# A change to a kernel

A Trainium2 kernel in raw Bass. Each change is traced through the code before it is run; then its result is given, and at the end why.

## The inputs

From the reference program:

~~~python
kernel_name = 'mk_seq_postln_d1_jaxref_r8_e1e9b4'
~~~

The reference program's inputs, by name, type and shape:

~~~text
L0_attn_hidden_states: float32 [4, 1024, 256]
L0_attn_wq: float32 [256, 256]
L0_attn_wk: float32 [256, 64]
L0_attn_wv: float32 [256, 64]
L0_attn_wo: float32 [256, 256]
L0_ffn_gate_w: int32 [1024, 256]
L0_ffn_gate_scale: float32 [1024]
L0_ffn_up_w: int32 [1024, 256]
L0_ffn_up_scale: float32 [1024]
L0_ffn_down_w: int32 [256, 1024]
L0_ffn_down_scale: float32 [256]
~~~

## The kernel

This version passes the check below. Parts that the changes do not touch are left out, as marked.

~~~python
from contextlib import ExitStack
import concourse.bass as bass
from concourse import mybir
B, S, E = 4, 1024, 256
T = B * S
H, HKV, D = 16, 4, 16
G = H // HKV
I = 1024
ZERO_POINT = 128.0
EPS = 1e-5
P = 128
CH = 512
KE = E // P
KI = I // P
HALF = D // 2
PAIRS = B * HKV // 2
UNITS = 2
QH = S // CH
KT = S // P
COMBOS = 3
GROUPS = 2
GROUP = P // GROUPS
ROWS = COMBOS * D
Q_PART, K_PART = (0, 0, 1), (0, 1, 0)
# ... lines 25 to 30 left out
BANKS = 3
# ... lines 32 to 34 left out
HALVES = UNITS * QH
STORES = 16 * (G + 1)
QK = 3
PARTS = (2, 4, 7)
LAG = 2
TT = CH // P
# ... lines 41 to 46 left out
def layer(nc, x, xT, wq, wk, wv, wo, gate_w, gate_scale, up_w, up_scale, down_w, down_scale,
          cos, sin_q, sin_k, identity, out):
    ctx = ExitStack()
    with ctx:
        def sb(name, shape, dt=fp32, scope=ctx):
            return scope.enter_context(nc.sbuf_tensor(name, shape, dt))
        def sem(name):
            return ctx.enter_context(nc.semaphore(name))
        q_parts = nc.dram_tensor("q_parts", (2, PAIRS, UNITS, G * D, S), fp32).ap()
        k_parts = nc.dram_tensor("k_parts", (2, B * HKV, D, S + CH), fp32).ap()
        sums_d = nc.dram_tensor("sums_d", (UNITS * G, S), fp32).ap()
        inv_d = nc.dram_tensor("inv_d", (UNITS * G, S), fp32).ap()
        v_all = sb("v_all", [P, B * HKV, KT, 2 * D])
        attn = sb("attn", [P, PAIRS, S])
        wo_sb = sb("wo_sb", [P, KE, E])
        wo_h, wo_l = sb("wo_h", [P, KE, E], f32r), sb("wo_l", [P, KE, E], f32r)
        ident = sb("ident", [P, P])
# ... lines 64 to 84 left out
        inv_rows = sb("inv_rows", [P, S])
# ... lines 86 to 92 left out
        rstd = sb("rstd", [P, TT])
        minus_mean, offset = sb("minus_mean", [P, TT]), sb("offset", [P, TT])
        attn_l = [sb(f"attn_l{c}", [P, KE, CH], f32r) for c in range(2)]
# ... lines 96 to 108 left out
        attn_h = [sb(f"attn_h{c}", [P, KE, CH], f32r, three) for c in range(2)]
        x_res = [sb(f"x_res{c}", [P, TT, E], fp32, three) for c in range(2)]
        x1T_h, x1T_l = [sb("x1T_h0", [P, KE, CH], f32r, three)], [sb("x1T_l0", [P, KE, CH], f32r, three)]
        x1 = [sb(f"x1_{c}", [P, TT, E], fp32, three) for c in range(2)]
# ... lines 113 to 124 left out
        pair_bank = [ctx.enter_context(nc.psum_tensor(f"pair_bank{c}", [P, 2, CH], fp32)) for c in range(2)]
        ring_bank = [ctx.enter_context(nc.psum_tensor(f"ring_bank{c}", [P, CH], fp32)) for c in range(BANKS)]
# ... lines 127 to 129 left out
        weights_loaded = sem("weights_loaded")
# ... lines 131 to 138 left out
        kmax_loaded = [sem(f"kmax_loaded{s}") for s in range(UNITS)]
        kv_loaded = [sem(f"kv_loaded{s}") for s in range(UNITS)]
# ... lines 141 to 146 left out
        attn_stored = [sem(f"attn_stored{c}") for c in range(QH)]
        sums_loaded, inv_ready, inv_stored, inv_loaded, norm_done = (sem(n) for n in ("sums_loaded", "inv_ready", "inv_stored", "inv_loaded", "norm_done"))
        raw_loaded, w_cast, w_high, w_split = sem("raw_loaded"), sem("w_cast"), sem("w_high"), sem("w_split")
        low_ready, low_loaded, any_low_ready, use_low_ready = sem("low_ready"), sem("low_loaded"), sem("any_low_ready"), sem("use_low_ready")
        wo_h_ready, wo_split, attn_h_ready = sem("wo_h_ready"), sem("wo_split"), sem("attn_h_ready")
        attn_in_ready, res_loaded = sem("attn_in_ready"), [sem(f"res_loaded{c}") for c in range(2)]
        wo_ready, res_added, stats_ready, mv_ready = sem("wo_ready"), sem("res_added"), sem("stats_ready"), sem("mv_ready")
        offset_ready, offset2_ready = sem("offset_ready"), sem("offset2_ready")
        eps_added, rstd_ready, x1_ready = sem("eps_added"), sem("rstd_ready"), sem("x1_ready")
        x1T_ready, x1T_h_ready, x1T_l_ready = sem("x1T_ready"), sem("x1T_h_ready"), sem("x1T_l_ready")
        gu_ready, silu_ready, hid_ready, hid_h_ready, hid_l_ready = sem("gu_ready"), sem("silu_ready"), sem("hid_ready"), sem("hid_h_ready"), sem("hid_l_ready")
        down_ready, scaled, sum_ready = sem("down_ready"), sem("scaled"), sem("sum_ready")
        stats2_ready, mv2_ready, eps2_added, rstd2_ready, y_ready = sem("stats2_ready"), sem("mv2_ready"), sem("eps2_added"), sem("rstd2_ready"), sem("y_ready")
        out_stored = [sem(f"out_stored{c}") for c in range(2)]
# ... lines 161 to 178 left out
        def taken(pos):
            part = by_act[:pos + 1]
            return (above_ready, sum(part)) if by_act[pos] else (ring_used, len(part) - sum(part))
        def taken_through(key):
            pos = places[key]
            return ring_used, pos + 1 - sum(by_act[:pos + 1])
# ... lines 185 to 197 left out
        def _(sp):
            def load_q(pair, k):
                s, qh = k // QH, k % QH
                for r in range(GROUPS):
                    for combo in range(COMBOS):
                        src = q_parts[Q_PART[combo], pair, s].rearrange("(j r) t -> r j t", r=D)
                        row = r * GROUP + combo * D
                        sp.dma_start(q_sb[k][row:row + D].bitcast(fp32), src[:, 2 * r:2 * r + 2, qh * CH:(qh + 1) * CH]).then_inc(q_loaded[k], 16)
            def load_k(dst, pair, s, done):
                for r in range(GROUPS):
                    for combo in range(COMBOS):
                        row = r * GROUP + combo * D
                        part = k_parts[K_PART[combo], 2 * pair + s]
                        sp.dma_start(dst[s][row:row + D].bitcast(fp32), part if dst is k_max else part[:, 0:S]).then_inc(done[s], 16)
            def load_kv(pair, s):
                load_k(k_sb, pair, s, kv_loaded)
            def load_x(b, c):
                sp.dma_start(x_in[c][:], xT_v[:, :, bass.ds(b * S + c * CH, CH)]).then_inc(x_loaded[c], 16)
# ... lines 216 to 221 left out
            for dst, src in ((ident, identity), (wo_sb, wo.rearrange("(k p) n -> p k n", p=P)), (gate_s, gate_scale),
                             (up_s, up_scale), (down_s, down_scale)):
                sp.dma_start(dst[:], src).then_inc(weights_loaded, 16)
            def projections(b, first, last):
                if last:
# ... lines 227 to 236 left out
                    load_q(0, QH)
                for c in range(2):
                    cols = slice(c * CH, (c + 1) * CH)
                    if not last:
                        sp.wait_ge(proj_ready, 8 * b + 4 * c + 4)
                        load_x(b + 1, c)
                    for j in range(QK):
                        slot = QK * c + j
                        for part, buf, ready, count in ((0, high, hi_ready, 2 * QK * b + slot + 1), (1, low, lo_ready[j], 2 * b + c + 1)):
                            sp.wait_ge(ready, count)
                            if j < 2:
                                dst = q_parts[part, bass.ds(2 * b, 2)].rearrange("q s (j r) t -> (q s j) r t", r=D)
                                sp.dma_start(dst[:, j * HALF:(j + 1) * HALF, cols], buf[slot][:].bitcast(fp32)).then_inc(stored[slot], 16)
                            else:
                                dst = k_parts[part, bass.ds(HKV * b, HKV)]
# ... lines 252 to 255 left out
            def store_gap(b):
                for part, buf, ready in ((0, gap_h, gap_h_ready), (1, gap_l, gap_l_ready)):
                    sp.wait_ge(ready, b + 1)
                    dst = k_parts[part, bass.ds(HKV * b, HKV)]
                    for half in range(2):
                        sp.dma_start(dst[:, half * HALF:(half + 1) * HALF, S:S + CH], buf[half * 32:half * 32 + 32, :].bitcast(fp32)).then_inc(gap_stored, 16)
            each(B, projections)
            for slot in range(2 * QK):
                sp.wait_ge(stored[slot], stores(slot) * B)
            sp.wait_ge(gap_stored, 64 * B)
            sp.wait_ge(v_used, 2 * B)
            def store_pv(pair, k):
                s, qh = k // QH, k % QH
                cols = slice(qh * CH, (qh + 1) * CH)
                sp.wait_ge(pv_copied, HALVES * pair + k + 1)
                for j in range(G):
                    rows = slice(s * 64 + j * D, s * 64 + (j + 1) * D)
                    sp.dma_start(attn[rows, pair, cols], pv_sb[qh][32 * j:32 * j + D, :]).then_inc(attn_stored[qh], 16)
                sp.dma_start(sums_d[s * G:(s + 1) * G, cols], pv_sb[qh][D::2 * D, :]).then_inc(attn_stored[qh], 16)
            def load_sums(pair):
                for c in range(QH):
                    sp.wait_ge(attn_stored[c], 2 * STORES * pair + 2 * STORES)
                sp.dma_start(sums[:], sums_d.rearrange("h (i u) -> (h i) u", u=PER)).then_inc(sums_loaded, 16)
            def spread_inverses(pair):
                sp.wait_ge(inv_ready, pair + 1)
                if not (isinstance(pair, int) and pair == 0):
                    sp.wait_ge(norm_done, pair)
                sp.dma_start(inv_d.rearrange("h (i u) -> (h i) u", u=PER), inv_sums[:]).then_inc(inv_stored, 16)
                sp.wait_ge(inv_stored, 16 * pair + 16)
                for h in range(UNITS * G):
                    sp.dma_start(inv_rows[h * D:(h + 1) * D, :], inv_d[h:h + 1].broadcast_to([D, S])).then_inc(inv_loaded, 16)
            def load_shift(pair, k, split):
                sp.wait_ge(*split)
                for r in range(GROUPS):
                    heads = G // GROUPS * QT
# ... lines 291 to 294 left out
            load_shift(0, 0, taken_through((0, "split")))
            def attention(p, first, last):
                for k in range(HALVES):
                    n = HALVES * p + k
                    if not (first and k == 0):
                        if not last or k == 0:
# ... lines 301 to 303 left out
                    elif not last:
                        load_q(p + 1, k - 1)
                    if k == 0:
                        if not last:
                            sp.wait_ge(*taken_through((n + 1, MAXES - 1)))
# ... lines 309 to 312 left out
                    if k == QH and not last:
                        sp.wait_ge(pv_done, 8 * n)
                        load_kv(p + 1, 0)
                        sp.wait_ge(*taken_through((n + 1, MAXES - 1)))
# ... lines 317 to 323 left out
                    if k == QH and last:
                        sp.wait_ge(w_split, 6)
                        for c in range(2):
                            sp.dma_start(x_res[c][:], x_v[c]).then_inc(res_loaded[c], 16)
                    if k == 1 and not first:
                        spread_inverses(p - 1)
                    if k == HALVES - 1 and last:
                        sp.wait_ge(low_ready, 3)
                        sp.dma_start(low_row[:].rearrange("o (p n) -> o p n", n=3), low_max[:]).then_inc(low_loaded, 16)
                    if k < HALVES - 1:
                        load_shift(p, k + 1, taken_through((n + 1, "split")))
                    elif not last:
                        load_shift(p + 1, 0, taken_through((n + 1, "split")))
            each(PAIRS, attention)
            store_pv(PAIRS - 1, HALVES - 1)
            load_sums(PAIRS - 1)
            spread_inverses(PAIRS - 1)
            def store_y(m, c, count):
                sp.wait_ge(y_ready, count)
                sp.dma_start(out_v[m], y[c][:]).then_inc(out_stored[c], 16)
            def ffn(b, first, last):
                for c in range(2):
                    m = 2 * b + c
# ... lines 347 to 356 stand in the diff
        def _(pool):
            pool.memset(v_all[:, :, :, D:2 * D], 1.0).then_inc(memsets, 1)
            pool.memset(neg_half[:], -0.5).then_inc(memsets, 1)
            pool.wait_ge(memsets, 2)
            for s in range(UNITS):
                for r in range(GROUPS):
                    upper = slice(r * GROUP + GROUP // 2, (r + 1) * GROUP)
# ... lines 364 to 370 left out
            def low_part(n, slot, j, guard):
# ... lines 372 to 376 left out
                pool.tensor_tensor(low[slot][0:rows], src[0:rows], high[slot][0:rows].bitcast(fp32), ALU.subtract).then_inc(lo_ready[j], 1)
            def projections(b, first, last):
                for c in range(2):
                    for j in range(QK):
# ... lines 381 to 389 left out
                        pool.tensor_tensor(dst[0:rows], by_cos[slot % 2][0:rows], by_sin[slot % 2][0:rows],
                                           ALU.add if j else ALU.subtract).then_inc(rot_ready, 1)
# ... lines 392 to 399 left out
            each(B, projections)
            low_part(2 * QK * B - 1, 2 * QK - 1, QK - 1, None)
            for slot in range(2 * QK):
                pool.wait_ge(stored[slot], stores(slot) * B)
            pool.wait_ge(gap_stored, 64 * B)
            pool.wait_ge(v_used, 2 * B)
            for n, (w, w_h, w_l) in enumerate(((gate_w, gate_h, gate_l), (up_w, up_h, up_l), (down_w, down_h, down_l))):
                flat_h, flat_l = (t[:].rearrange("p k n -> p (k n)") for t in (w_h, w_l))
                rows = w.shape[0] // 2
                for half in range(2):
# ... lines 410 to 413 left out
                    pool.dma_start(w_raw[:].rearrange("p (k n) -> p k n", n=w.shape[1]),
                                   w[half * rows:(half + 1) * rows].rearrange("(k p) n -> p k n", p=P)).then_inc(raw_loaded, 16)
                    pool.wait_ge(raw_loaded, 16 * (i + 1))
                    if i:
                        pool.wait_ge(w_split, i)
                    pool.tensor_scalar(w_f[:], w_raw[:], -ZERO_POINT, None, ALU.add).then_inc(w_cast, 1)
                    pool.wait_ge(w_cast, i + 1)
# ... lines 421 to 426 stand in the diff
                pool.wait_ge(inv_loaded, 16 * UNITS * G * (p + 1))
                pool.tensor_tensor(attn[:, p, :], attn[:, p, :], inv_rows[:], ALU.mult).then_inc(norm_done, 1)
            def bring_attn(m, c, k):
# ... lines 430 to 436 stand in the diff
            def rsqrt(m, ve, r, mm, off, added, done, used, off_done):
                pool.wait_ge(added, 2 * m + 2)
                if m:
                    pool.wait_ge(used, TT * m)
                pool.tensor_tensor(r[:], ve[:], neg_half[:], ALU.pow).then_inc(done, 1)
                pool.wait_ge(done, m + 1)
                pool.tensor_tensor(off[:], mm[:], r[:], ALU.mult).then_inc(off_done, 1)
            def rsqrt1(m):
                rsqrt(m, var_eps, rstd, minus_mean, offset, eps_added, rstd_ready, x1_ready, offset_ready)
            def rsqrt2(m):
                rsqrt(m, var_eps2, rstd2, minus_mean2, offset2, eps2_added, rstd2_ready, y_ready, offset2_ready)
            normalize(0, True, False)
            for pair in range(1, PAIRS - 1):
                if pair == PAIRS - 2:
                    for c in range(2):
                        for k in range(KE):
                            bring_attn(c, c, k)
                normalize(pair, False, False)
            rsqrt1(0)
            def ffn(b, first, last):
                for c in range(2):
                    m = 2 * b + c
                    for it in range(KI):
                        n = KI * m + it
# ... lines 461 to 474 stand in the diff
        def _(dve):
            dve.wait_ge(consts_loaded, 16 * 3)
            def projections(b, first, last):
                for c in range(2):
                    cols = slice(c * CH, (c + 1) * CH)
                    for j in range(QK):
# ... lines 481 to 484 left out
                        if j < 2:
# ... lines 486 to 488 left out
                            dve.tensor_tensor(by_cos[slot][:], pair_bank[c][:, j, :], cos_sb[:, cols], ALU.mult).then_inc(parts_ready, 1)
                            dve.tensor_tensor(by_sin[slot][:], pair_bank[c][:, 1 - j, :], sinq_sb[:, cols], ALU.mult).then_inc(parts_ready, 1)
                        else:
                            rows, mid = HKV * D, HKV * HALF
                            src = ring_bank[c][0:rows, :]
                            dve.wait_ge(proj_ready, 8 * b + 4 * c + 3)
                            dve.wait_ge(rot_ready, n - 1)
                            dve.tensor_tensor(by_cos[slot][0:rows], src, cos_sb[0:rows, cols], ALU.mult).then_inc(parts_ready, 1)
                            dve.tensor_tensor(by_sin[slot][0:mid], src[mid:rows], sink_sb[mid:rows, cols], ALU.mult).then_inc(parts_ready, 1)
                            dve.tensor_tensor(by_sin[slot][mid:rows], src[0:mid], sink_sb[0:mid, cols], ALU.mult).then_inc(parts_ready, 1)
                        if j == QK - 1:
# ... lines 500 to 502 left out
                            dve.tensor_tensor(low[QK * c][:], rotated[0][:], high[QK * c][:].bitcast(fp32), ALU.subtract).then_inc(lo_ready[0], 1)
            def key_gap(b):
# ... lines 505 to 507 left out
                dve.tensor_tensor(gap[:], rotated_k[0][0:HKV * D], rotated_k[1][0:HKV * D], ALU.subtract).then_inc(gap_ready, 1)
                dve.wait_ge(gap_h_ready, b + 1)
                dve.tensor_tensor(gap_l[:], gap[:], gap_h[:].bitcast(fp32), ALU.subtract).then_inc(gap_l_ready, 1)
            each(B, projections)
            key_gap(B - 1)
# ... lines 513 to 515 left out
            def entry(key):
                dve.wait_ge(ring_ready, places[key] + 1)
                return ring_bank[places[key] % BANKS]
            def take_max(half, e):
# ... lines 520 to 525 left out
                col = ((GROUPS * r + i) * QT + qt) * QH + kind
                if paired(half, t, r):
                    sem_above, count = taken(places[half, e - GROUPS])
                    dve.wait_ge(sem_above, count)
                    buf = above[(count - 1) % 2]
                    dve.tensor_tensor_reduce(out=buf[:], in0=bank[:], in1=buf[:], scale=1.0, scalar=-3.0e38, op0=ALU.add, op1=ALU.max,
# ... lines 532 to 534 left out
            def row_maxima(half):
                dve.wait_ge(*taken_through((half, MAXES - 1)))
                dve.tensor_reduce(row_max[half % 2][:], block_max[half % 2][:].rearrange("p (r k) -> p r k", k=QH), AX.X, ALU.max).then_inc(row_max_ready, 1)
            def split_shift(bank, half, index, guard):
                if guard is not None:
                    dve.wait_ge(*guard)
                dve.tensor_copy(shift[half % 2][:, 0, :], bank[0:G * QT, 0:P]).then_inc(shift_h_ready, 1)
                dve.wait_ge(shift_h_ready, index + 1)
                dve.tensor_tensor(shift[half % 2][:, 1, :], bank[0:G * QT, 0:P], shift[half % 2][:, 0, :].bitcast(fp32), ALU.subtract).then_inc(ring_used, 1)
            for half in range(2):
                for e in range(MAXES):
                    if (half, e) == (1, EARLY):
                        split_shift(entry((0, "split")), 0, 0, None)
                    take_max(half, e)
                row_maxima(half)
            def attention(p, first, last):
                for k in range(HALVES):
                    n = HALVES * p + k
                    more = not (last and k >= HALVES - 2)
                    nxt = not (last and k == HALVES - 1)
# ... lines 555 to 557 left out
                    if nxt:
                        guard = None if first and k == 0 else (shift_loaded[(k - 1) % HALVES], SHIFTS * (p + (1 if k else 0)))
                        split_shift(entry((n + 1, "split")), k + 1, n + 1, guard)
# ... lines 561 to 571 left out
            each(PAIRS, attention)
            dve.wait_ge(w_split, 6)
            for n, w_l in enumerate((gate_l, up_l, down_l)):
                dve.tensor_reduce(low_max[:, n:n + 1], w_l[:].bitcast(fp32), AX.XY, ALU.max, apply_absolute_value=True).then_inc(low_ready, 1)
            dve.wait_ge(weights_loaded, 16 * 5)
            def bn_stats(src, st, ready):
                for t in range(TT):
                    dve.bn_stats(st[:, t, :], src[:, t, :]).then_inc(ready, 1)
            def bn_aggregate(m, st, st_ready, mv, ready, ve, mm, used, added):
                dve.wait_ge(st_ready, TT * m + TT)
                dve.memset(wait_carrier[:], 0.0)
                for t in range(TT):
                    dve.bn_aggr(mv[:, t, :], st[:, t, :]).then_inc(ready, 1)
                dve.wait_ge(ready, TT * m + TT)
                if m:
                    dve.wait_ge(used, m)
                dve.tensor_scalar(mm[:], mv[:, :, 0], -1.0, None, ALU.mult).then_inc(added, 1)
                dve.tensor_scalar(ve[:], mv[:, :, 1], EPS, None, ALU.add).then_inc(added, 1)
            def add_residual(m, c):
                dve.wait_ge(res_loaded[c], 8 * (m - c) + 16)
                for h in range(2):
                    dve.wait_ge(wo_ready, 2 * m + h + 1)
                    part = x_res[c][:, 2 * h:2 * h + 2, :].rearrange("p t e -> p (t e)")
                    dve.tensor_tensor(part, ring_bank[h][:], part, ALU.add).then_inc(res_added, 1)
            def norm1_stats(m, c):
                dve.wait_ge(res_added, 2 * m + 2)
                bn_stats(x_res[c], stats, stats_ready)
            def norm1_aggregate(m):
                bn_aggregate(m, stats, stats_ready, mean_var, mv_ready, var_eps, minus_mean, offset_ready, eps_added)
            def split_x1T(m, c):
                for k in range(KE):
                    dve.wait_ge(x1T_h_ready, 2 * m + k + 1)
                    dve.tensor_tensor(x1T_l[c][:, k, :], ring_bank[k][:], x1T_h[c][:, k, :].bitcast(fp32), ALU.subtract).then_inc(x1T_l_ready, 1)
            def scale_down(m, c, fresh, count):
                if not fresh:
                    dve.wait_ge(out_stored[c], count)
                for t in range(TT):
                    dve.wait_ge(down_ready, 2 * m + t // 2 + 1)
                    dve.tensor_tensor(y[c][:, t, :], sum_bank[t // 2][:, (t % 2) * E:(t % 2 + 1) * E], down_s[:], ALU.mult).then_inc(scaled, 1)
            def add_x1(m, c):
                flat = y[c][:].rearrange("p t e -> p (t e)")
                dve.wait_ge(scaled, TT * m + TT)
                dve.tensor_tensor(flat, flat, x1[c][:].rearrange("p t e -> p (t e)"), ALU.add).then_inc(sum_ready, 1)
            def norm2_stats(m, c):
                dve.wait_ge(sum_ready, m + 1)
# ... lines 617 to 625 stand in the diff
            dve.wait_ge(low_loaded, 16)
# ... lines 627 to 633 stand in the diff
                    prev = not (first and c == 0)
# ... lines 635 to 640 stand in the diff
                        dve.scalar_tensor_tensor(out=hid[it % 2][:], in0=pair_bank[it % 2][:, 1, :], scalar=up_s[:, it:it + 1], in1=silu[it % 2][:],
# ... lines 642 to 666 stand in the diff
            norm2_stats(2 * B - 1, 1)
            norm2_aggregate(2 * B - 1)
        @block.scalar
        def _(act):
            def projections(b, first, last):
                for c in range(2):
                    for j in range(QK):
# ... lines 674 to 683 left out
                        if j == 1:
                            act.wait_ge(proj_ready, 8 * b + 4 * c + 4)
                            act.wait_ge(memsets, 1)
                            dst = v_all[:, bass.ds(HKV * b, HKV), c * TT:(c + 1) * TT, 0:D].rearrange("p h t d -> p t h d")
                            act.activation(dst, sum_bank[c][:, 0:TT * HKV * D].rearrange("p (t h d) -> p t h d", t=TT, h=HKV), ACT.Copy).then_inc(v_used, 1)
# ... lines 689 to 693 left out
            each(B, projections)
            gap_high(B - 1)
            def difference(half, t):
                for e in range(2):
                    r, kind = blocks(half, t)[e]
                    if kind == 2:
                        key = (half, 4 * t + e)
                        act.wait_ge(ring_ready, places[key] + 1)
                        count = taken(places[key])[1]
                        if count > 2:
                            act.wait_ge(*last_reader[count - 2])
                        act.activation(above[(count - 1) % 2][:], ring_bank[places[key] % BANKS][:], ACT.Relu).then_inc(above_ready, 1)
            for half in range(2):
                for t in range(KT):
                    difference(half, t)
            def split_x1T(m, c):
                for k in range(KE):
                    act.wait_ge(x1T_ready, 2 * m + k + 1)
                    act.activation(x1T_h[c][:, k, :], ring_bank[k][:], ACT.Copy).then_inc(x1T_h_ready, 1)
            def copy_pv(n, k, guard):
                act.wait_ge(pv_done, 8 * n + 8)
                if guard is not None:
                    act.wait_ge(*guard)
                act.activation(pv_sb[k % QH][:], pv_bank[:], ACT.Copy).then_inc(pv_copied, 1)
            def attention(p, first, last):
                for k in range(HALVES):
                    n = HALVES * p + k
                    for t in range(KT):
                        g = KT * n + t
                        if n + 2 < HALVES * PAIRS:
                            difference(n + 2, t)
                        for pr in range(2):
                            act.wait_ge(scores_ready, 2 * g + pr + 1)
                            if pr == 0 and not (first and k == 0 and t < 2):
                                act.wait_ge(pv_done, g - 1)
                            act.activation(probs[t % 2][:, 2 * pr:2 * pr + 2, :], pair_bank[pr][:], ACT.Exp, scale=D ** -0.5).then_inc(probs_ready, 1)
                        if t == 0 and not (first and k == 0):
# ... lines 731 to 740 stand in the diff
                    act.activation(dst[:, t, :], src[:, t, :], ACT.Identity, bias=off[:, t:t + 1], scale=r[:, t:t + 1]).then_inc(done, 1)
            def norm1_apply(m, c):
                if m > 1:
                    act.wait_ge(sum_ready, m - 1)
                apply_norm(m, x_res[c], x1[c], rstd, offset, offset_ready, x1_ready)
# ... lines 746 to 754 stand in the diff
            def ffn(b, first, last):
                for c in range(2):
# ... lines 757 to 778 stand in the diff
            pe.wait_ge(proj_loaded, 16 * 3)
            def projections(b, first, last):
                for c in range(2):
                    pe.wait_ge(x_loaded[c], 16 * b + 16)
                    for j in range(QK):
                        if not first:
                            pe.wait_ge(parts_ready, PARTS[-1] * (2 * b + c - 2) + (PARTS[1] if j < 2 else PARTS[2]))
                        dst = pair_bank[c][:, j, :] if j < 2 else ring_bank[c][0:HKV * D, :]
                        w = wq_sb[:, :, j * P:(j + 1) * P] if j < 2 else wk_sb[:]
                        for k in range(KE):
                            ins = pe.matmul(dst, w[:, k, :], x_in[c][:, k, :], start=(k == 0), stop=(k == KE - 1))
                        ins.then_inc(proj_ready, 1)
                    if not first:
                        pe.wait_ge(v_used, 2 * b + c - 1)
                    for t in range(TT):
                        for k in range(KE):
                            ins = pe.matmul(sum_bank[c][:, t * HKV * D:(t + 1) * HKV * D], x_in[c][:, k, t * P:(t + 1) * P], wv_sb[:, k, :],
                                            start=(k == 0), stop=(k == KE - 1))
                    ins.then_inc(proj_ready, 1)
            each(B, projections)
            pe.wait_ge(parts_ready, PARTS[-1] * 2 * B)
            pe.wait_ge(v_used, 2 * B)
            pe.wait_ge(weights_loaded, 16 * 5)
            pe.wait_ge(memsets, 18)
            def free_bank(key):
# ... lines 804 to 806 left out
                return ring_bank[pos % BANKS]
            def max_block(half, e):
# ... lines 809 to 813 left out
                pe.matmul(bank[:], q_sb[k][rows, i, qt * P:(qt + 1) * P], k_max[k // QH][rows, kind * CH:(kind + 1) * CH],
                          start=True, stop=True).then_inc(ring_ready, 1)
            def transpose_max(half):
                pe.wait_ge(row_max_ready, half + 1)
                bank = free_bank((half, "split"))
                pe.transpose(bank[0:G * QT, 0:P], row_max[half % 2][:], ident[:]).then_inc(ring_ready, 1)
# ... lines 820 to 825 left out
                        transpose_max(0)
                    max_block(k, e)
            def pv(g, n, k, t, first_use):
                head = 2 * (n // HALVES) + k // QH
                if t == 0 and not first_use:
                    pe.wait_ge(pv_copied, n)
                for j in range(G):
# ... lines 833 to 858 stand in the diff
                    s = k // QH
                    more = not (last and k >= HALVES - 2)
                    nxt = not (last and k == HALVES - 1)
                    x = (k + 2) % HALVES
                    for t in range(KT):
                        g = KT * n + t
                        if t == 0:
                            pe.wait_ge(shift_loaded[k], SHIFTS * p + SHIFTS)
                            if k % QH == 0:
                                pe.wait_ge(kv_loaded[s], TERMS * (p + 1))
                        if t == 0 and more:
                            pe.wait_ge(q_loaded[x], TERMS * p + (TERMS if k < 2 else 2 * TERMS))
                            if k % QH == 0:
                                pe.wait_ge(kmax_loaded[x // QH], TERMS * p + (TERMS if k < 2 else 2 * TERMS))
                        def scores(pr):
                            if not (first and k == 0 and t == 0):
                                pe.wait_ge(probs_ready, 2 * g + pr - 1)
                            for r in range(GROUPS):
                                rows = slice(r * GROUP, (r + 1) * GROUP)
                                ins = pe.matmul(pair_bank[pr][:, r, :], k_sb[s][rows, t * P:(t + 1) * P], q_sb[k][rows, pr, :],
                                                start=True, stop=True)
                            ins.then_inc(scores_ready, 1)
# ... lines 881 to 885 left out
                        if t == 1 and nxt:
# ... lines 887 to 890 left out
                        if t in MIXED:
                            maxima(3)
                        if not (first and k == 0 and t == 0):
                            pe.wait_ge(probs_ready, 2 * g)
                            if t:
                                pv(g - 1, n, k, t - 1, first and k == 0)
                            else:
# ... lines 898 to 908 stand in the diff
            def feed_forward(low_weights):
                def gate_up(m, c, it, fresh):
                    if not fresh:
                        pe.wait_ge(hid_ready, KI * m + it - 1)
                    for u, (w_h, w_l) in enumerate(((gate_h, gate_l), (up_h, up_l))):
                        terms = [(w_h, x1T_h), (w_h, x1T_l)] + ([(w_l, x1T_h)] if low_weights else [])
                        terms = [(w, v, k) for w, v in terms for k in range(KE)]
                        for q, (w, v, k) in enumerate(terms):
                            ins = pe.matmul(pair_bank[it % 2][:, u, :], w[:, k, it * P:(it + 1) * P], v[c][:, k, :], start=(q == 0), stop=(q == len(terms) - 1))
                    ins.then_inc(gu_ready, 1)
                def down(m, k):
                    pe.wait_ge(hid_l_ready, KI * m + k + 1)
                    terms = [(hid_h, down_h), (hid_l, down_h)] + ([(hid_h, down_l)] if low_weights else [])
                    for t in range(TT):
                        for q, (v, w) in enumerate(terms):
                            ins = pe.matmul(sum_bank[t // 2][:, (t % 2) * E:(t % 2 + 1) * E], v[:, k, t * P:(t + 1) * P], w[:, k, :],
                                            start=(k == 0 and t % 2 == 0 and q == 0), stop=(k == KI - 1 and t % 2 == 1 and q == len(terms) - 1),
                                            skip_group_check=True)
                        if k == KI - 1 and t % 2:
                            ins.then_inc(down_ready, 1)
                def ffn(b, first, last):
                    for c in range(2):
                        m = 2 * b + c
# ... lines 932 to 953 stand in the diff
            with pe.If(low_weights):
                feed_forward(True)
            with pe.Else():
                feed_forward(False)
def rope_tables(np):
    inv = (1.0 / np.float32(10000.0) ** (np.arange(0, D, 2, dtype=np.float32) / np.float32(D))).astype(np.float32)
    angle = np.arange(S, dtype=np.float32)[:, None] * inv[None, :]
    return np.cos(angle).T.astype(np.float32), np.sin(angle).T.astype(np.float32)
def kernel(**inputs):
# ... lines 963 to 967 left out
    by_half = lambda w: w.reshape(E, -1, 2, HALF).transpose(0, 2, 1, 3).reshape(E, -1)
    flat = a["L0_attn_hidden_states"].reshape(T, E)
    arrays = {
# ... lines 971 to 977 left out
        "gate_scale": a["L0_ffn_gate_scale"].reshape(KI, P).T,
        "up_w": a["L0_ffn_up_w"].T,
        "up_scale": a["L0_ffn_up_scale"].reshape(KI, P).T,
        "down_w": a["L0_ffn_down_w"].T,
        "down_scale": np.broadcast_to(a["L0_ffn_down_scale"], (P, E)),
# ... lines 983 to 990 left out
    out = nc.dram_tensor("out", (T, E), fp32, kind="ExternalOutput").ap()
    layer(nc, *args, out)
    result = run_bass_kernel_spmd(nc, [arrays], core_ids=[0]).results[0]["out"]
    return result.reshape(B, S, E)
~~~

## The check

Each version is built for the chip and then run in the instruction-level simulator with its race detector on. The run must end, and the outputs must be finite and agree with the reference within bounds. A version can fail by a data race, a semaphore race, a deadlock, NaN or inf, wrong values, a read of memory that it has not written, or a refusal by the build. The simulator fills memory that was never written with NaN and refuses most reads of bytes that still belong to an earlier tile.

## Change 1, to the kernel above

~~~diff
--- before.py
+++ after.py
@@ -347,10 +347,11 @@
                     if not last:
                         sp.wait_ge(x1_ready, TT * m + TT)
                         sp.dma_start(x_res[c][:], x_v[m + 2]).then_inc(res_loaded[c], 16)
-                    if not (first and c == 0):
-                        store_y(m - 1, 1 - c, TT * m)
+                    if not first:
+                        store_y(m - 2, c, TT * (m - 1))
             each(B, ffn)
-            store_y(2 * B - 1, 1, 2 * B * TT)
+            store_y(2 * B - 2, 0, TT * (2 * B - 1))
+            store_y(2 * B - 1, 1, TT * 2 * B)
             for c in range(2):
                 sp.wait_ge(out_stored[c], 16 * B)
         @block.gpsimd
@@ -421,6 +422,15 @@
                     pool.tensor_copy(flat_h[:, cols], w_f[:]).then_inc(w_high, 1)
                     pool.wait_ge(w_high, i + 1)
                     pool.tensor_tensor(flat_l[:, cols], w_f[:], flat_h[:, cols].bitcast(fp32), ALU.subtract).then_inc(w_split, 1)
+            pool.wait_ge(weights_loaded, 16 * 5)
+            pool.tensor_copy(wo_h[:], wo_sb[:]).then_inc(wo_h_ready, 1)
+            pool.wait_ge(wo_h_ready, 1)
+            pool.tensor_tensor(wo_l[:], wo_sb[:], wo_h[:].bitcast(fp32), ALU.subtract).then_inc(wo_split, 1)
+            def normalize_last(c):
+                pool.wait_ge(attn_stored[c], 2 * STORES * PAIRS)
+                pool.wait_ge(inv_loaded, 16 * UNITS * G * PAIRS)
+                part = attn[:, PAIRS - 1, c * CH:(c + 1) * CH]
+                pool.tensor_tensor(part, part, inv_rows[:, c * CH:(c + 1) * CH], ALU.mult).then_inc(norm_done, 1)
             def normalize(p, first, last):
                 for c in range(QH):
                     pool.wait_ge(attn_stored[c], 2 * STORES * p + 2 * STORES)
@@ -430,7 +440,7 @@
                 if m > 1:
                     pool.wait_ge(wo_ready, 2 * m - 2)
                 src = attn[:, 2 * (m // 2) + k, c * CH:(c + 1) * CH]
-                pool.wait_ge(norm_done, 2 * (m // 2) + 2)
+                pool.wait_ge(norm_done, min(2 * (m // 2) + 2, PAIRS) + (1 if m >= 2 * B - 2 else 0))
                 pool.tensor_copy(attn_h[c][:, k, :], src).then_inc(attn_h_ready, 1)
                 pool.wait_ge(attn_h_ready, 2 * m + k + 1)
                 pool.tensor_tensor(attn_l[c][:, k, :], src, attn_h[c][:, k, :].bitcast(fp32), ALU.subtract).then_inc(attn_in_ready, 1)
@@ -461,14 +471,14 @@
                         pool.wait_ge(hid_ready, n + 1)
                         pool.wait_ge(hid_h_ready, n + 1)
                         pool.tensor_tensor(hid_l[:, it, :], hid[it % 2][:], hid_h[:, it, :].bitcast(fp32), ALU.subtract).then_inc(hid_l_ready, 1)
+                        if it < KE and not last:
+                            bring_attn(m + 2, c, it)
                         if it == 2 and not (last and c == 1):
                             rsqrt1(m + 1)
-                        if it == 4 and first and c == 0:
-                            normalize(PAIRS - 1, False, True)
-                        if it in (0, 3) and not last:
-                            bring_attn(m + 2, c, it // 3)
-                        if it == 5 and not (first and c == 0):
+                        if it == 4 and not (first and c == 0):
                             rsqrt2(m - 1)
+                        if it in (5, 6) and first and c == 0:
+                            normalize_last(it - 5)
             each(B, ffn)
             rsqrt2(2 * B - 1)
         @block.vector
@@ -617,9 +627,6 @@
                 bn_stats(y[c], stats2, stats2_ready)
             def norm2_aggregate(m):
                 bn_aggregate(m, stats2, stats2_ready, mean_var2, mv2_ready, var_eps2, minus_mean2, offset2_ready, eps2_added)
-            dve.tensor_copy(wo_h[:], wo_sb[:]).then_inc(wo_h_ready, 1)
-            dve.wait_ge(wo_h_ready, 1)
-            dve.tensor_tensor(wo_l[:], wo_sb[:], wo_h[:].bitcast(fp32), ALU.subtract).then_inc(wo_split, 1)
             add_residual(0, 0)
             norm1_stats(0, 0)
             norm1_aggregate(0)
@@ -627,7 +634,14 @@
             dve.reduce_max(any_low[:], low_row[:], axis=AX.X).then_inc(any_low_ready, 1)
             dve.wait_ge(any_low_ready, 1)
             dve.tensor_scalar(use_low[:], any_low[:], 0.0, None, ALU.is_gt).then_inc(use_low_ready, 1)
-            split_x1T(0, 0)
+            dve.wait_ge(offset_ready, 1)
+            for t in range(TT):
+                dve.tensor_scalar(x1[0][:, t, :], x_res[0][:, t, :], rstd[:, t:t + 1], offset[:, t:t + 1], ALU.mult, ALU.add).then_inc(x1_ready, 1)
+            for k in range(KE):
+                dve.wait_ge(x1T_ready, k + 1)
+                dve.tensor_copy(x1T_h[0][:, k, :], ring_bank[2][:]).then_inc(x1T_h_ready, 1)
+                dve.wait_ge(x1T_h_ready, k + 1)
+                dve.tensor_tensor(x1T_l[0][:, k, :], ring_bank[2][:], x1T_h[0][:, k, :].bitcast(fp32), ALU.subtract).then_inc(x1T_l_ready, 1)
             def ffn(b, first, last):
                 for c in range(2):
                     m = 2 * b + c
@@ -635,6 +649,8 @@
                     nxt = not (last and c == 1)
                     for it in range(KI):
                         n = KI * m + it
+                        if it == 6 and nxt:
+                            split_x1T(m + 1, 1 - c)
                         dve.wait_ge(silu_ready, n + 1)
                         if not (first and c == 0 and it < 2):
                             dve.wait_ge(hid_l_ready, n - 1)
@@ -642,25 +658,17 @@
                                                  op0=ALU.mult, op1=ALU.mult).then_inc(hid_ready, 1)
                         if it == 0 and not prev:
                             invert(PAIRS - 1, PAIRS)
-                        if it == 0 and prev:
+                        if it == 1 and prev:
                             scale_down(m - 1, 1 - c, first or c == 0, 16 * b)
                         if it == 1 and nxt:
                             add_residual(m + 1, 1 - c)
-                        if it == 2 and nxt:
                             norm1_stats(m + 1, 1 - c)
-                        if it == 3:
-                            if nxt:
-                                norm1_aggregate(m + 1)
-                            if prev:
-                                add_x1(m - 1, 1 - c)
-                        if it == 5:
-                            if prev:
-                                norm2_stats(m - 1, 1 - c)
-                                norm2_aggregate(m - 1)
-                        if it == 6 and nxt:
-                            split_x1T(m + 1, 1 - c)
-                    if c == 1 and not first and not last:
-                        dve.wait_ge(out_stored[1], 16 * b)
+                            norm1_aggregate(m + 1)
+                        if it == 3 and prev:
+                            add_x1(m - 1, 1 - c)
+                        if it == 4 and prev:
+                            norm2_stats(m - 1, 1 - c)
+                            norm2_aggregate(m - 1)
             each(B, ffn)
             scale_down(2 * B - 1, 1, False, 16 * (B - 1))
             add_x1(2 * B - 1, 1)
@@ -731,10 +739,6 @@
                             prev = (k - 1) % HALVES
                             guard = None if first and k < 3 else (attn_stored[prev % QH], 2 * STORES * p + (STORES * ((k - 1) // QH) if k else -STORES))
                             copy_pv(n - 1, prev, guard)
-                        if last and k == HALVES - 1 and t == KT - 5:
-                            norm1_apply(0, 0)
-                        if last and k == HALVES - 1 and t == KT - 2:
-                            split_x1T(0, 0)
             def apply_norm(m, src, dst, r, off, ready, done):
                 act.wait_ge(ready, m + 1)
                 for t in range(TT):
@@ -746,9 +750,9 @@
             def norm2_apply(m, c):
                 apply_norm(m, y[c], y[c], rstd2, offset2, offset2_ready, y_ready)
             each(PAIRS, attention)
-            copy_pv(HALVES * PAIRS - 1, HALVES - 1, (attn_stored[(HALVES - 1) % QH], 2 * STORES * PAIRS - STORES))
             act.wait_ge(weights_loaded, 16 * 5)
             act.activation(table_carrier[:], neg_half[:, 0:1], ACT.Silu)
+            copy_pv(HALVES * PAIRS - 1, HALVES - 1, (attn_stored[(HALVES - 1) % QH], 2 * STORES * PAIRS - STORES))
             def hid_high(n, it):
                 act.wait_ge(hid_ready, n + 1)
                 act.activation(hid_h[:, it, :], hid[it % 2][:], ACT.Copy).then_inc(hid_h_ready, 1)
@@ -757,22 +761,21 @@
                     m = 2 * b + c
                     for it in range(KI):
                         n = KI * m + it
+                        if it == 6 and not (last and c == 1):
+                            split_x1T(m + 1, 1 - c)
+                        if n:
+                            hid_high(n - 1, (it - 1) % KI)
                         act.wait_ge(gu_ready, n + 1)
                         if not (first and c == 0 and it < 2):
                             act.wait_ge(hid_ready, n - 1)
                         act.activation(silu[it % 2][:], pair_bank[it % 2][:, 0, :], ACT.Silu, scale=gate_s[:, it:it + 1]).then_inc(silu_ready, 1)
-                        if it:
-                            hid_high(n - 1, it - 1)
-                        elif not (first and c == 0):
-                            act.wait_ge(down_ready, 2 * m)
+                        if it == 0 and not first:
+                            norm2_apply(m - 2, c)
                         if it == 4 and not (last and c == 1):
                             norm1_apply(m + 1, 1 - c)
-                        if it == 6 and not (last and c == 1):
-                            split_x1T(m + 1, 1 - c)
-                        if it == 7 and not (first and c == 0):
-                            norm2_apply(m - 1, 1 - c)
-                    hid_high(KI * m + KI - 1, KI - 1)
             each(B, ffn)
+            hid_high(2 * B * KI - 1, KI - 1)
+            norm2_apply(2 * B - 2, 0)
             norm2_apply(2 * B - 1, 1)
         @block.tensor
         def _(pe):
@@ -833,26 +836,32 @@
                     ins = pe.matmul(pv_bank[32 * j:32 * j + 2 * D, :], v_all[:, head, t, :], probs[t % 2][:, 2 * (j % 2) + j // 2, :],
                                     start=(t == 0), stop=(t == KT - 1))
                 ins.then_inc(pv_done, 1)
-            def project_out(m, c, fresh):
+            def project_part(m, c, h, first, count):
+                terms = [(t, v, w, k) for t in (0, 1) for v, w in ((attn_h, wo_h), (attn_l, wo_h), (attn_h, wo_l)) for k in range(KE)]
+                for q in range(first, first + count):
+                    t, v, w, k = terms[q]
+                    ins = pe.matmul(ring_bank[h][:, t * E:(t + 1) * E], v[c][:, k, (2 * h + t) * P:(2 * h + t + 1) * P], w[:, k, :],
+                                    start=(q % 6 == 0), stop=(q % 6 == 5))
+                if first + count == len(terms):
+                    ins.then_inc(wo_ready, 1)
+            def project_out(m, c):
                 pe.wait_ge(attn_in_ready, 2 * m + 2)
-                if fresh:
-                    pe.wait_ge(wo_split, 1)
-                    pe.wait_ge(*taken_through((HALVES * PAIRS - 1, "split")))
                 for h in range(2):
-                    if not fresh:
-                        pe.wait_ge(x1T_l_ready, 2 * m - 1 + h)
-                    for t in (2 * h, 2 * h + 1):
-                        terms = [(v, w, k) for v, w in ((attn_h, wo_h), (attn_l, wo_h), (attn_h, wo_l)) for k in range(KE)]
-                        for q, (v, w, k) in enumerate(terms):
-                            ins = pe.matmul(ring_bank[h][:, (t % 2) * E:(t % 2 + 1) * E], v[c][:, k, t * P:(t + 1) * P], w[:, k, :],
-                                            start=(q == 0), stop=(q == len(terms) - 1))
-                    ins.then_inc(wo_ready, 1)
+                    pe.wait_ge(x1T_l_ready, 2 * m - 1 + h)
+                    project_part(m, c, h, 0, 12)
             def transpose_x1(m, c):
                 pe.wait_ge(x1_ready, TT * m + TT)
                 for k in range(KE):
                     for t in range(TT):
                         ins = pe.transpose(ring_bank[k][:, t * P:(t + 1) * P], x1[c][:, t, k * P:(k + 1) * P], ident[:])
                     ins.then_inc(x1T_ready, 1)
+            def transpose_first(k):
+                pe.wait_ge(x1_ready, TT)
+                if k:
+                    pe.wait_ge(x1T_l_ready, k)
+                for t in range(TT):
+                    ins = pe.transpose(ring_bank[2][:, t * P:(t + 1) * P], x1[0][:, t, k * P:(k + 1) * P], ident[:])
+                ins.then_inc(x1T_ready, 1)
             def attention(p, first, last):
                 for k in range(HALVES):
                     n = HALVES * p + k
@@ -898,11 +907,19 @@
                                 pv(g - 1, n - 1, (k - 1) % HALVES, KT - 1, True)
                         if t not in MIXED:
                             maxima(3)
-                        if last and k == HALVES - 1:
-                            if t == 0:
-                                project_out(0, 0, True)
-                            if t == KT - 3:
-                                transpose_x1(0, 0)
+                        if last and k >= QH:
+                            if k == QH and t == 0:
+                                pe.wait_ge(wo_split, 1)
+                                pe.wait_ge(attn_in_ready, 4)
+                            if k == QH and t == 2:
+                                pe.wait_ge(*taken_through((HALVES * PAIRS - 1, "split")))
+                            if k == HALVES - 1 and t % 3 == 0 and t < 6:
+                                pe.wait_ge(res_added, t // 3 + 1)
+                            first_t = 2 if k == QH else 0
+                            if first_t <= t < first_t + 6:
+                                project_part(k - QH, k - QH, (t - first_t) // 3, 4 * ((t - first_t) % 3), 4)
+                            if k == HALVES - 1 and t in (4, 6):
+                                transpose_first((t - 4) // 2)
             each(PAIRS, attention)
             last_g = KT * HALVES * PAIRS - 1
             pe.wait_ge(w_split, 6)
@@ -932,22 +949,25 @@
                         pe.wait_ge(x1T_l_ready, 2 * m + 2)
                         for it in range(KI):
                             gate_up(m, c, it, first and c == 0 and it < 2)
+                            if it < LAG:
+                                if m:
+                                    down(m - 1, KI - LAG + it)
+                                if m and it == LAG - 1 and not (last and c == 1):
+                                    project_out(m + 1, 1 - c)
+                                continue
                             if it == LAG:
                                 if first and c == 0:
                                     pe.wait_ge(pv_copied, HALVES * PAIRS)
                                 else:
                                     pe.wait_ge(scaled, TT * m)
-                            if it >= LAG:
-                                down(m, it - LAG)
+                            down(m, it - LAG)
                             if it == 5 and not (last and c == 1):
                                 transpose_x1(m + 1, 1 - c)
-                        if not last:
-                            project_out(m + 2, c, False)
+                    if last:
                         for k in range(KI - LAG, KI):
-                            down(m, k)
+                            down(2 * B - 1, k)
                 pe.wait_ge(probs_ready, 2 * last_g + 2)
                 pv(last_g, HALVES * PAIRS - 1, HALVES - 1, KT - 1, True)
-                project_out(1, 1, False)
                 each(B, ffn)
             pe.wait_ge(use_low_ready, 1)
             low_weights = pe.value_load(use_low[0:1, 0:1], min_val=0, max_val=1)
~~~

### Trace

1. Hunks, in order.
 - SP ffn: the y store moves from tile m-1 to tile m-2, with two tail stores (y, y_ready, out_stored).
 - Pool: takes over wo_h/wo_l; new `normalize_last` (attn, inv_rows, norm_done).
 - `bring_attn`: new norm_done count.
 - Pool ffn: `bring_attn`, `rsqrt2` and the last normalize move.
 - DVE prologue: loses the wo split, gains x1[0] and x1T_h/x1T_l[0] through ring_bank[2].
 - DVE ffn: steps move; `dve.wait_ge(out_stored[1], 16 * b)` goes.
 - ACT: loses tile 0's norm and split; `copy_pv` moves; the ffn order changes and the down_ready wait goes.
 - PE: projections 0 and 1 are cut into parts inside the last pair; `transpose_first` is new; the last two downs and project_out move into the next tile.

2. SP stores. B=4, so m runs 0 to 7. `store_y(m - 2, c, TT * (m - 1))` covers tiles 0 to 5 at m=2 to 7; the tail covers 6 (count 28) and 7 (count 32). Each out_stored[c] reaches 64, matching `16 * B`. Parity holds, since m-2 has buffer c. Every tile is stored once.

3. Pool wo split. `weights_loaded` at 80 covers wo_sb. Pool already writes f32r in `flat_h`, so the operands are legal. `wo_h_ready` separates the copy from the subtract, and PE waits `wo_split`. Closed.

4. norm_done. PAIRS=8. Pairs 0 to 6 give 7 and `normalize_last` gives 2, total 9. bring_attn(4) asks 6; bring_attn(6) and (7) ask 8+1=9. The two increments come at m=0, it 5 and 6, and bring_attn(6) comes at m=4 on the same in-order queue. `normalize_last` waits for attn_stored at 1280 and inv_loaded at 1024, the full counts. If the ffn index were symbolic and the comparisons read as true, the count would be 9, already met by b=1.

5. PE parts in the last pair. HALVES=4 and QH=2. At k=2, t=2 the wait `taken_through((31,"split"))` frees the ring; no maxima follow since `more` is false. Parts at t=2..4 fill ring_bank[0] and t=5..7 fill ring_bank[1]. Twelve terms make two groups of six with `start=(q % 6 == 0)`, so the second group starts after the first has ended. At k=3, t=0 and t=3, `res_added` at 1 and 2 shows that DVE has read each bank before tile 1 overwrites it. wo_ready goes 1, 2, 3, 4 in tile order.

6. Can PE hang there? attn_in_ready 4 comes from Pool at pair 6, after normalize(5), which needs inverses spread during p=6. res_added needs x_res, loaded by SP at k=2, and wo_ready from k=2. `transpose_first` at t=4 needs x1_ready 4, hence DVE past `low_loaded`, hence SP's k=3 block. The printed wait there is `low_ready` 3, which DVE supplies earlier. SP's lines 317 to 323 are left out; nothing printed closes a cycle.

7. Tile 0 on DVE. `offset_ready` 1 guards rstd and offset, since Pool made rstd first. Both scalars are [P,1] fp32. Do two engines incrementing x1_ready make an ambiguous wait? ACT adds its first four for tile 1 only after offset_ready 2, and Pool's rsqrt1(1) waits x1_ready 4, so all of DVE's increments come first. x1T_h_ready is ordered likewise through PE's tile-1 transpose. ring_bank[2] gets k=1 only after x1T_l_ready 1.

8. ACT's removed `down_ready` wait. hid_high writes hid_h[:, 0] of tile m at it=1, after gu_ready 8m+1. PE queued down(m-1, 0..5) before gate_up(m, 0), and the Trainium skill's TensorE page says matmuls start and complete in program order. down(m-1, 6) precedes gate_up(m, 1), while slot 6 is rewritten at it=7. Slot 7 also follows. Pool's hid_l sits behind hid_h_ready. No fault.

9. The ffn cycle, middle tile. PE at it=1 issues down(m-1, 7) and project_out(m+1), then at it=2 waits `scaled` 4m. DVE at it=1 runs scale_down(m-1), then add_residual(m+1), which wants wo_ready 2m+3 and 2m+4 from that project_out. Stats at it=1, rsqrt1 at it=2, norm1_apply at it=4, transposes at PE it=5 and both splits at it=6 run forward. norm2_apply(m-2) at ACT it=0 uses rsqrt2(m-2) from Pool's m-1. No cycle.

10. y reuse, with the removed DVE wait. The surviving call is `scale_down(m - 1, 1 - c, first or c == 0, 16 * b)`; inside, `if not fresh: dve.wait_ge(out_stored[c], count)`.
 - c=1 writes y[0]. b=1 writes tile 2 after out_stored[0] 16 (store 0); b=2 writes tile 4 after 32. Guarded.
 - c=0 writes y[1] with fresh true, so it does not wait. b=1 writes tile 1, the first use. b=2 (m=4) writes tile 3 over tile 1; b=3 (m=6) writes tile 5 over tile 3.
 In the earlier version the guard was `if c == 1 and not first and not last: dve.wait_ge(out_stored[1], 16 * b)`: at the end of b=1 it asked 16 and at the end of b=2 it asked 32, exactly stores 1 and 3. That line is now deleted and no replacement appears.

11. Does something else order store 1 before the write at m=4? SP issues store_y(1, 1) at its m=3 after y_ready 8. The DMA reads y[1] and raises only out_stored[1]. The printed waiters on it are the final scale_down(7, 1, False, 48) and SP's end. DVE's observed out_stored[0] at 16 concerns store 0. y_ready orders ACT's write before the DMA, not the DMA's read before DVE's write. Later loads of x_res on the same SP queue do not help here: before the write at m=4, DVE waits for no load issued after store 1, and the Trainium skill's DMA page gives the completion semaphore as the ordering available. The store is issued about a tile earlier, so its values would probably survive, but the pair is unordered.

12. Weighing. Counts, banks and progress close on the printed lines. The fault is DVE's `tensor_tensor(y[c][:, t, :], ...)` for tile 3, first met at m=4, it=1, against the DMA reading tile 1's y[1]; tile 5 repeats it against store 3. It is missing from the dependence graph on every schedule, so the race detector should report a data race on SBUF before any wrong value shows.

Verdict before the run: it fails with a data race (chance of passing: 6 in 100).

### Result

The version failed with a data race.

~~~text
RaceCondition: Single-core race (core 0)
WRITE(v_all) without proper synchronization with prior op READ(v_all) that updates out_stored1 to 16, but this WRITE only waited on out_stored1 >= 0. The prior op is SDMA packets on HWDGE queue of SP (qSPDynamicHW) engines 0,1,2,3,4,5,6,7,8,9,10,11,12,13,14,15 (#859 on engine 0).
Prior Instruction I-1164 :  SP DMACopy wait:S[y_ready]>=8 out=[dt.float32@out_set+131072:[[256, 128], [32768, 4], [1, 256]]] in=[dt.float32@v_all_set+1024:[[4096, 128], [256, 4], [1, 256]]] queue=qSPDynamicHW mode=Copy oob_is_err=True cce_op=AluOpType.bypass single_packet=False ant_dge_precooked=True  update:S[out_stored1]+=16
Current Instruction I-4371 : DVE TensorTensor wait:S[down_ready]>=7 out=[dt.float32@v_all_set+1024:[[4096, 128], [1, 256]]] in=[dt.float32@pv_bank_set:[[512, 128], [1, 256]], dt.float32@down_s_set:[[256, 128], [1, 256]]] op=AluOpType.mult  update:S[scaled]++1
~~~

## Trying a fix

Steps 10 and 11 found this: I-1164 is the store of tile 1, issued at `y_ready` 8 and raising `out_stored1` to 16. I-4371, with `down_ready` 7, is tile 3's `scale_down` at m=4, which passes fresh as true. The deleted DVE wait must return; it covers tile 5 too.

~~~diff
--- before.py
+++ after.py
@@ -670,4 +670,6 @@
                             norm2_stats(m - 1, 1 - c)
                             norm2_aggregate(m - 1)
+                    if c == 1 and not first and not last:
+                        dve.wait_ge(out_stored[1], 16 * b)
             each(B, ffn)
             scale_down(2 * B - 1, 1, False, 16 * (B - 1))
~~~

After b=1 DVE waits for 16, the store of tile 1, before writing tile 3; after b=2 it waits for 32, before tile 5. Tile 7 already waits for 48. SP issues those stores at m=3 and m=5, once ACT has applied norm 2 at it=0 of the same tile, so neither needs a later DVE step and no cycle appears. The remaining risk is a second race or wrong value hidden behind this one in the reordered ffn. Chance of passing: 87 in 100.

The patched version passed the check.

The pass confirms that the restored wait closes both reuses, tiles 3 and 5, and that the reordered ffn hid no second fault that the check meets; the patched version was not run on a chip. The wait cures the fault. It stands before the `hid` multiplies of it=0 and it=1 at m=4 and m=6, so it orders them after the store too, which the fault does not need. The other place is the `scale_down` call: for c=0 at b=2 and b=3 it would pass fresh as false and the count `16 * (b - 1)`.

## Why change 1 failed

The rule that decides the case is that a write over a DMA's source must be ordered after that DMA's read. `y_ready` orders only what comes before the store. The Trainium skill's DMA page supports this: the completion semaphore is the ordering that an author has.

Before the change the wait at the end of b=1 and b=2 protected these lines, because the `scale_down` call skips its own wait at c=0. A chip has no guarantee either, though the store's wait is met about a tile earlier, so corruption there is unproven.

The trace in hindsight. Steps 10 and 11 decided it: the deleted wait was the only guard on y[1] for tiles 3 and 5, and nothing else gave the order. Step 12 named the pair that was reported. Its tile 5 against store 3 is a second instance of the same fault, and the patched version waits for 32 there. Step 6 rested partly on left-out lines 317 to 323. The patched version keeps every other line of the change, so its pass settles, for the simulator, the doubts in steps 4 to 9 on progress, banks and counts. How a chip would time the store against the write stays open.

To carry over. When a change removes a wait, list each later write to the buffer that the wait guarded, and find for each what still orders it after the DMA's read. A call that skips its own wait, as here through its `fresh` argument, may have relied on the removed one.
